# A change to a kernel

A Trainium2 kernel in raw Bass. Each change is traced through the code before it is run; then its result is given, and at the end why.

## The inputs

From the reference program:

~~~python
kernel_name = 'mk_seq_postln_d1_jaxref_r8_49c300'
~~~

The reference program's inputs, by name, type and shape:

~~~text
L0_attn_x: float32 [32, 256, 128]
L0_attn_wq: float32 [128, 128]
L0_attn_wk: float32 [128, 128]
L0_attn_wv: float32 [128, 128]
L0_attn_wo: float32 [128, 128]
L0_attn_bo: float32 [128]
L0_ffn_w1_w: float32 [512, 128]
L0_ffn_w1_s: float32 [512]
L0_ffn_w2_w: float32 [512, 128]
L0_ffn_w2_s: float32 [512]
L0_ffn_h1_w: float32 [512, 512]
L0_ffn_h1_s: float32 [512]
L0_ffn_h2_w: float32 [512, 512]
L0_ffn_h2_s: float32 [512]
L0_ffn_w3_w: float32 [128, 512]
L0_ffn_w3_s: float32 [128]
~~~

## The kernel

This version passes the check below. Parts that the changes do not touch are left out, as marked.

~~~python
from contextlib import ExitStack
import numpy as np
import concourse.bass as bass
from concourse import mybir
F32 = mybir.dt.float32
F32R = mybir.dt.float32r
BF16 = mybir.dt.bfloat16
ACT = mybir.ActivationFunctionType
ALU = mybir.AluOpType
AX_X = mybir.AxisListType.X
AX_XY = mybir.AxisListType.XY
P = 128
BATCH = 32
SEQ = 256
D = 128
HEADS = 16
DH = D // HEADS
BLK = SEQ // P
HALF = HEADS // 2
GROUP = 4
VCOLS = 32
# ... lines 22 to 24 left out
CB = CHUNK // P
CHUNKS = BATCH * SEQ // CHUNK
EPS = 1e-5
# ... lines 28 to 42 stand in the diff
def wait(eng, sem, value):
    if not isinstance(value, int) or value > 0:
        eng.wait_ge(sem, value)
def wait_apart(eng, sem, value, passed):
    wait(eng, sem, value)
# ... lines 48 to 56 stand in the diff
    return b * HEADS + before + 1
def live(index, count):
    return not isinstance(index, int) or 0 <= index < count
def drive(eng, step, first, loop_from, loop_to, last, unroll):
    for t in range(first, loop_from):
# ... lines 62 to 65 left out
    for t in range(loop_to, last + 1):
        step(t, t % 2)
class Carried:
    def __init__(self, nc, ctx):
        def sb(name, shape, dt=F32):
            return ctx.enter_context(nc.sbuf_tensor(name, shape, dt))
        def sem(name):
            return ctx.enter_context(nc.semaphore(name))
        self.id_sb = sb("id_sb", [P, P])
        self.minus_half = sb("minus_half", [P, CB])
        self.x_in = sb("x_in", [P, CB, D])
        self.x_parts = sb("x_parts", [P, 2, CHUNK], F32R)
# ... lines 78 to 82 left out
        self.res = [sb(f"res{i}", [P, BLK, D]) for i in range(2)]
# ... lines 84 to 92 left out
def norm_x1(nc, pool, b, par, carried, passed):
    mv = carried.meanvar[par]
    vareps, rstd = carried.vareps, carried.rstd
    wait_apart(pool, carried.stats_done, (b + 1) * BLK, passed)
    nc.gpsimd.tensor_scalar(vareps[:], mv[:, :, 1], EPS, None, ALU.add).then_inc(carried.eps_done, 1)
    wait(pool, carried.eps_done, b + 2)
    nc.gpsimd.tensor_tensor(rstd[:], vareps[:], carried.minus_half[:, 0:BLK], ALU.pow).then_inc(carried.rstd_done, 1)
    wait(pool, carried.rstd_done, b + 1)
    wait_apart(pool, carried.x1_stored, (b - 1) * DMA, passed)
    for a in range(BLK):
        ins = nc.gpsimd.tensor_scalar(carried.x1_sb[par][:, a, :], carried.res[par][:, a, :], mv[:, a, 0:1],
                                      rstd[:, a:a + 1], ALU.subtract, ALU.mult)
    ins.then_inc(carried.x1_done, 1)
def load_chunk(sp, x1_dram, c, dst, signal):
    for n in range(CHUNK // SEQ):
        sp.dma_start(dst[:, n * BLK:(n + 1) * BLK, :],
                     x1_dram.rearrange("(c n) p a d -> c p n a d", n=CHUNK // SEQ)[c, :, n, :, :]).then_inc(signal, DMA)
def attention(nc, wts, x, xT, wqT, wkT, wvT, woT, bo, qscale, ident, eye, corner, rows, x1_dram, qk_dram, raw_w, scales,
              carried):
    slope = slopes()
    with ExitStack() as ctx:
        def sb(name, shape, dt=F32):
            return ctx.enter_context(nc.sbuf_tensor(name, shape, dt))
        def sem(name):
            return ctx.enter_context(nc.semaphore(name))
# ... lines 118 to 124 stand in the diff
        bo_sb = sb("bo_sb", [P, D])
        qscale_sb = sb("qscale_sb", [P, D])
        eye_f = sb("eye_f", [P, 2, P])
# ... lines 128 to 134 stand in the diff
        xT_sb = [sb(f"xT_sb{i}", [P, SEQ]) for i in range(2)]
# ... lines 136 to 145 stand in the diff
        ones = sb("ones", [P, VCOLS])
        raw = sb("raw", [P, RAW_BUFS, HID])
        ps_a = [ctx.enter_context(nc.psum_tensor(f"ps_a{i}", [P, 512], F32)) for i in range(3)]
        ps_b = [ctx.enter_context(nc.psum_tensor(f"ps_b{i}", [P, 512], F32)) for i in range(2)]
        ps_o = ctx.enter_context(nc.psum_tensor("ps_o", [P, 2, SEQ], F32))
        ps_m = [ctx.enter_context(nc.psum_tensor(f"ps_m{i}", [P, 512], F32)) for i in range(2)]
        passed = {e: sem(f"passed_{e}") for e in ("sp", "dve", "pool")}
        qk_const_landed = sem("qk_const_landed")
        const_landed = sem("const_landed")
        const_set, wq_scaled = sem("const_set"), sem("wq_scaled")
        rows_landed = sem("rows_landed")
# ... lines 157 to 168 stand in the diff
        o_turned, recip_done, normed = sem("o_turned"), sem("recip_done"), sem("normed")
        oT_done, oT_copied = sem("oT_done"), sem("oT_copied")
        wo_done, res_done = sem("wo_done"), sem("res_done")
# ... lines 172 to 176 left out
        for (hi, lo), src in zip(wts, raw_w):
            kt, n = src.shape[1:]
            for a in range(0, kt, HID // n):
                pieces.append(tuple(w[:, a:a + HID // n, :] for w in (hi, lo, src)))
# ... lines 181 to 189 left out
        STEPS = dict(first=-2, loop_from=3, loop_to=BATCH - 3, last=BATCH + 1, unroll=2)
        FIRST = STEPS["first"]
        block = ctx.enter_context(nc.Block())
        @block.sync
        def _(sp):
            sp.dma_start(xT_sb[0][:], xT[0]).then_inc(xT_landed, DMA)
            for dst, src in ((wq_sb, wqT), (qscale_sb, qscale), (wk_sb, wkT)):
                sp.dma_start(dst[:], src).then_inc(qk_const_landed, DMA)
            sp.dma_start(rows_sb, rows).then_inc(rows_landed, DMA)
            for dst, src in ((eye_f, eye), (corner_f, corner), (id_sb, ident), (wv_sb, wvT), (wo_sb, woT), (bo_sb, bo)):
                sp.dma_start(dst[:], src).then_inc(const_landed, DMA)
            sp.wait_ge(xT_landed, DMA)
            sp.dma_start(xT_sb[1][:], xT[1]).then_inc(xT_landed, DMA)
            sp.dma_start(x_sb[0][:], x[0].rearrange("(a p) d -> p a d", p=P)).then_inc(x_landed, DMA)
            def stack(b, par, hf):
# ... lines 205 to 232 stand in the diff
                    max_rows(t, s, 1)
                if live(t - 3, BATCH):
                    wait_apart(sp, x1_done, t - 2, passed["sp"])
# ... lines 236 to 247 stand in the diff
                        sp.wait_ge(rows_laid[s], 2)
                    stack(t + 2, s, 0)
                if live(t + 1, BATCH):
                    max_rows(t + 1, 1 - s, 0)
                if live(t + 1, BATCH) and live(t, BATCH):
                    wait_apart(sp, xb_done, t, passed["sp"])
                    wait_apart(sp, x_landed, (t + 1) * DMA, passed["sp"])
                    sp.dma_start(x_sb[1 - s][:], x[t + 1].rearrange("(a p) d -> p a d", p=P)).then_inc(x_landed, DMA)
                if isinstance(t, int) and t == BATCH - 2:
# ... lines 257 to 260 left out
                if isinstance(t, int) and t == BATCH:
# ... lines 262 to 266 left out
        def _(pe):
# ... lines 268 to 272 left out
            def score_exp(b, par, k, kb):
                h = k ^ 1
                g, j = h % GROUPS, h // GROUPS
                rows_of = slice(g * TILE, g * TILE + KB)
                pe.matmul(ps_b[k % 2][:, kb * SEQ:(kb + 1) * SEQ], k_stack[par][rows_of, j, kb * P:(kb + 1) * P],
                          q_stack[par][rows_of, j, :], start=(kb == 0), stop=False, skip_group_check=True)
            def add_corner(ps, g, turned, sub):
                rows_of = slice(g * TILE, (g + 1) * TILE)
                out = ps[:].rearrange("p (b c) -> p b c", c=P)[:, 0:4:3, sub * TILE:(sub + 1) * TILE]
                return pe.matmul(out, eye_sb[rows_of, sub, :], corner_sb[rows_of, 2 * turned + sub, :, :], start=False,
                                 stop=True, skip_group_check=True)
            def scores(t, s, k):
                in_a, in_b = live(t + 1, BATCH), live(t, BATCH)
                if in_a:
                    if k % HALF == 0:
                        wait(pe, stacked[k // HALF], (t + 2) * GROUPS * DMA)
# ... lines 289 to 295 stand in the diff
                        score_max(t + 1, 1 - s, k, half)
                    if in_b:
                        score_exp(t, s, k, half)
                for sub in range(2):
                    if in_a:
                        mm_a = add_corner(ps_a[A_BANK[k]], k % GROUPS, 0, sub)
                    if in_b:
                        mm_b = add_corner(ps_b[k % 2], (k ^ 1) % GROUPS, 1, sub)
                if in_a:
                    mm_a.then_inc(scores_a, 1)
                if in_b:
                    mm_b.then_inc(scores_b, 1)
# ... lines 308 to 332 stand in the diff
                    pe.wait_ge(const_set, 2)
                if isinstance(t, int) and t == BATCH:
                    pe.wait_ge(carried.xin_landed, CHUNK // SEQ * DMA)
                    pe.wait_ge(max_done, BATCH * HEADS)
                    for a in range(CB):
                        mm = pe.transpose(ps_a[0][:, a * P:(a + 1) * P], carried.x_in[:, a, :], id_sb[:])
# ... lines 339 to 392 stand in the diff
            pe.wait_ge(lo_marked, 1)
            pe.wait_ge(exp_done, BATCH * HEADS)
# ... lines 395 to 415 stand in the diff
                        h = k ^ 1
                        wait(act, scores_b, t * HEADS + k + 1)
                        if k % GROUP == 0:
# ... lines 419 to 449 stand in the diff
                            nc.scalar.activation(pieces[n][0], raw_piece(n), ACT.Copy).then_inc(raw_hi, 1)
                    if isinstance(t, int) and t == FIRST and k == 15:
                        lay_rows(1)
# ... lines 453 to 456 left out
        def _(dve):
            def lay_rows(i):
                nc.vector.tensor_copy(qk_stack[i][:, 0, :, :], rows_sb[:, 0, :].unsqueeze(1).broadcast_to([P, HG, SEQ])
                                      ).then_inc(rows_laid[i], 1)
            def lay_constants():
# ... lines 462 to 479 stand in the diff
                    dve.wait_ge(carried.x_hi, 1)
                    nc.vector.tensor_tensor(carried.x_parts[:, 1, :], ps_a[0][:], carried.x_parts[:, 0, :].bitcast(F32),
                                            ALU.subtract).then_inc(carried.x_lo, 1)
                    dve.wait_ge(lo_seen, N_PIECES)
                    nc.vector.tensor_scalar(has_lo[:], lo_max[:], 0.0, None, ALU.not_equal).then_inc(lo_marked, 1)
                for k in range(HEADS):
                    if live(t + 1, BATCH):
                        if k % HALF == 0:
                            wait(dve, mT_done, (t + 1) * 2 + k // HALF - 1)
                        wait_apart(dve, scores_a, (t + 1) * HEADS + k + 1, passed["dve"])
# ... lines 490 to 498 stand in the diff
                        nc.vector.tensor_tensor(res[s][:].rearrange("p a d -> p (a d)"), ps_m[1][:, 0:BLK * D],
                                                xb_sb[s][:].rearrange("p a d -> p (a d)"), ALU.add).then_inc(res_done, 1)
# ... lines 501 to 518 stand in the diff
                            dve.wait_ge(raw_hi, n + 1)
                            nc.vector.tensor_tensor(lo, raw_piece(n), hi.bitcast(F32), ALU.subtract).then_inc(raw_split, 1)
                        for n in pieces_of(t, k - 3):
# ... lines 522 to 524 left out
                    if isinstance(t, int) and t == FIRST and k == 0:
                        lay_rows(0)
                    if isinstance(t, int) and t == FIRST and k == 7:
                        lay_constants()
                    if isinstance(t, int) and t == FIRST and k == 15:
                        lay_rows(1)
            dve.wait_ge(qk_const_landed, N_QK_CONST * DMA)
            nc.vector.tensor_tensor(wqs_sb[:], wq_sb[:], qscale_sb[:], ALU.mult).then_inc(wq_scaled, 1)
# ... lines 533 to 537 left out
        def _(pool):
            for i in range(2):
                nc.gpsimd.memset(v_aug[i][:, :, :, DH + 1:VCOLS], 0.0).then_inc(v_laid, 1)
                nc.gpsimd.memset(v_aug[i][:, :, :, DH:DH + 1], 1.0).then_inc(v_laid, 1)
# ... lines 542 to 561 stand in the diff
    with ExitStack() as ctx:
        def sb(name, shape, dt=F32):
            return ctx.enter_context(nc.sbuf_tensor(name, shape, dt))
        def sem(name):
            return ctx.enter_context(nc.semaphore(name))
        id_sb, minus_half, sc, sc3, x_in = carried.id_sb, carried.minus_half, carried.sc, carried.sc3, carried.x_in
        xh, xl = (carried.x_parts[:, i, :] for i in range(2))
        xin_landed, xT_done, x_hi, x_lo = carried.xin_landed, carried.xT_done, carried.x_hi, carried.x_lo
        x_res = sb("x_res", [P, CB, D])
# ... lines 571 to 577 left out
        res = sb("res_f", [P, CB, D])
# ... lines 579 to 585 left out
        ps_y = ctx.enter_context(nc.psum_tensor("ps_y", [P, 512], F32))
        ps_x = ctx.enter_context(nc.psum_tensor("ps_x", [P, 512], F32))
        passed = {e: sem(f"passed2_{e}") for e in ("sp", "dve", "pool")}
# ... lines 589 to 594 left out
        res_done, bn_done, stats_done = sem("res2_done"), sem("bn2_done"), sem("stats2_done")
# ... lines 596 to 603 left out
        def _(sp):
            def step(c, s):
                if live(c - 1, CHUNKS):
                    wait_apart(sp, res_done, c - 1, passed["sp"])
                    load_chunk(sp, x1_dram, c - 1, x_res, xres_landed)
                if live(c - 2, CHUNKS):
                    wait_apart(sp, out_done, c - 1, passed["sp"])
                    for n in range(NB):
                        sp.dma_start(out_c[c - 2, :, n, :, :], y_out[:, n * BLK:(n + 1) * BLK, :]).then_inc(out_stored, DMA)
                if live(c + 3, CHUNKS):
                    wait_apart(sp, xT_done, c + 3, passed["sp"])
# ... lines 615 to 626 left out
        def _(pe):
            def product(ps, o, wh, wl, ah, al, kt, ready=None):
                for k in range(kt):
# ... lines 630 to 636 left out
                    mm = pe.matmul(ps[:], w_hi, a_lo, start=False, stop=(k == kt - 1))
                return mm
            def step(c, s, lows):
# ... lines 640 to 644 left out
                if live(c - 1, CHUNKS):
                    wait(pe, res_done, c - 1)
# ... lines 647 to 656 left out
                if live(c + 2, CHUNKS):
                    wait(pe, xin_landed, (c + 3) * NB * DMA)
                    wait(pe, x_lo, c + 2)
                    for a in range(CB):
                        mm = pe.transpose(ps_x[:, a * P:(a + 1) * P], x_in[:, a, :], id_sb[:])
                    mm.then_inc(xT_done, 1)
                if live(c - 1, CHUNKS):
                    wait(pe, y_copied, c)
                    for a in range(CB):
                        mm = pe.transpose(ps_y[:, a * P:(a + 1) * P], y_sb[:, a * P:(a + 1) * P], id_sb[:])
                    mm.then_inc(y_turned, 1)
# ... lines 668 to 683 left out
        def _(act):
# ... lines 685 to 693 left out
            def step(c, s):
                if live(c, CHUNKS):
                    gelus(c, 0, l2_done, g2h, (l3_done, c * KT), (g3_lo, (c - 1) * KT), gelu2_done)
                for o in range(KT):
# ... lines 698 to 702 left out
                    if o == 1 and live(c - 1, CHUNKS):
                        wait(act, l4_done, c)
                        wait(act, y_turned, c - 1)
                        nc.scalar.activation(y_sb[:], ps_y[:], ACT.Copy, scale=sc3[:, 0:1]).then_inc(y_copied, 1)
                if live(c + 2, CHUNKS):
                    wait(act, xT_done, c + 3)
                    wait(act, up_in, (c + 2) * KT)
                    nc.scalar.activation(xh, ps_x[:], ACT.Copy).then_inc(x_hi, 1)
# ... lines 711 to 715 left out
        def _(dve):
            def lows(c, hi, lo, done, signal):
                for o in range(KT):
                    wait(dve, done, c * KT + o + 1)
                    nc.vector.tensor_tensor(lo[:, o, :], gelu_f[:, o, :], hi[:, o, :].bitcast(F32),
                                            ALU.subtract).then_inc(signal, 1)
            def normalise(c):
                wait(dve, rstd_done, c + 1)
                wait(dve, out_stored, c * NB * DMA)
                wait_apart(dve, stats_done, (c + 1) * CB, passed["dve"])
                for a in range(CB):
                    ins = nc.vector.tensor_scalar(y_out[:, a, :], res[:, a, :], meanvar[:, a, 0:1],
                                                  rstd[:, a:a + 1], ALU.subtract, ALU.mult)
                ins.then_inc(out_done, 1)
            def step(c, s):
# ... lines 731 to 734 left out
                if live(c + 1, CHUNKS):
# ... lines 736 to 744 left out
                    for i in range(KT + 1):
# ... lines 746 to 749 left out
                        if i > 0:
                            wait(dve, g1_hi, n)
                            nc.vector.tensor_tensor(g1l[:, i - 1, :], gate_f[:, i - 1, :], g1h[:, i - 1, :].bitcast(F32),
                                                    ALU.subtract).then_inc(g1_lo, 1)
                if live(c + 2, CHUNKS):
                    wait(dve, x_hi, c + 3)
                    nc.vector.tensor_tensor(xl, ps_x[:], xh.bitcast(F32), ALU.subtract).then_inc(x_lo, 1)
                if live(c - 1, CHUNKS):
# ... lines 758 to 760 left out
                    nc.vector.tensor_tensor(res[:].rearrange("p a d -> p (a d)"), ps_y[:],
                                            x_res[:].rearrange("p a d -> p (a d)"), ALU.add).then_inc(res_done, 1)
                if live(c, CHUNKS):
                    lows(c, g3h, g3l, gelu3_done, g3_lo)
                if live(c - 1, CHUNKS):
                    wait(dve, res_done, c)
                    for a in range(CB):
                        nc.vector.bn_stats(bn6[:, a, :], res[:, a, :]).then_inc(bn_done, 1)
                    wait_apart(dve, bn_done, c * CB, passed["dve"])
# ... lines 770 to 773 left out
            normalise(CHUNKS - 1)
        @block.gpsimd
        def _(pool):
            norm_x1(nc, pool, BATCH - 1, (BATCH - 1) % 2, carried, passed["pool"])
            def step(c, s):
                if live(c - 1, CHUNKS):
                    wait(pool, out_done, c - 1)
                    wait_apart(pool, stats_done, c * CB, passed["pool"])
                    nc.gpsimd.tensor_scalar(vareps[:], meanvar[:, :, 1], EPS, None, ALU.add).then_inc(eps_done, 1)
                    wait(pool, eps_done, c)
                    nc.gpsimd.tensor_tensor(rstd[:], vareps[:], minus_half[:], ALU.pow).then_inc(rstd_done, 1)
# ... lines 785 to 791 stand in the diff
            wts.append(tuple(ctx.enter_context(nc.sbuf_tensor(f"{name}_{part}", [P, kt, n], F32R)) for part in ("hi", "lo")))
        scales = [a[n] for n in ("w1_s", "w2_s", "h1_s", "h2_s", "w3_s")]
        carried = Carried(nc, ctx)
        raw_w = [a[n].rearrange("(k p) n -> p k n", p=P) for n in ("w1T", "w2T", "h1T", "h2T", "w3T")]
        attention(nc, wts, a["x"], a["xT"], a["wqT"], a["wkT"], a["wvT"], a["woT"], a["bo"], a["qscale"], a["ident"],
                  a["eye"], a["corner"], a["rows"], x1_dram, qk_dram, raw_w, scales, carried)
        ffn(nc, wts, x1_dram, out, carried)
def bias_rows():
    pos = np.arange(SEQ, dtype=np.float32)
    sub = np.arange(SEQ) // TILE
    first = (sub < 2).astype(np.float32)
    second = 1.0 - first
    sign_first = np.array([-1.0, 1.0, 1.0, 1.0], np.float32)[sub]
    sign_second = np.array([-1.0, -1.0, -1.0, 1.0], np.float32)[sub]
    pairs = [(first * pos, sign_first), (second * pos, sign_second), (-first, sign_first * pos), (-second, sign_second * pos)]
    rows = np.zeros((P, 2, SEQ), np.float32)
    for g in range(GROUPS):
        for r, (query, key) in enumerate(pairs):
            rows[g * TILE + STACK + r, 0], rows[g * TILE + STACK + r, 1] = query, key
        rows[g * TILE + MROW:g * TILE + KB, 1] = 1.0
    return rows
def shape_constants():
    i = np.arange(TILE, dtype=np.float32)
    above = -2.0 * np.maximum(i[None, :] - i[:, None], 0.0)
    corner = np.zeros((GROUPS, TILE, 2, 2, TILE), np.float32)
    corner[:, :, 0, 0], corner[:, :, 0, 1] = above, above.T
    corner[:, :, 1, 0], corner[:, :, 1, 1] = above.T, above
    eye = np.eye(P, dtype=np.float32).reshape(2, TILE, P).transpose(1, 0, 2)
    qscale = np.tile(1.0 / (np.array(slopes()).reshape(HG, GROUPS).T.reshape(-1) * np.sqrt(float(DH))), DH).astype(np.float32)
    return {
        "qscale": np.broadcast_to(qscale, (P, D)),
        "ident": np.eye(P, dtype=np.float32),
        "eye": np.concatenate([eye] * GROUPS, 0),
# ... lines 825 to 830 stand in the diff
    import concourse.bacc as bacc
    from concourse.bass_utils import run_bass_kernel_spmd
# ... lines 833 to 840 stand in the diff
        **shape_constants(),
    }
    nc = bacc.Bacc("TRN2", target_bir_lowering=False, num_devices=1)
    arrays, operands = {}, {}
    for name, value in laid.items():
        value = np.ascontiguousarray(value)
        arrays[f"in_{name}"] = value
        operands[name] = nc.dram_tensor(f"in_{name}", value.shape, mybir.dt.from_np(value.dtype), kind="ExternalInput").ap()
    out = nc.dram_tensor("out_0", (BATCH, SEQ, D), F32, kind="ExternalOutput").ap()
# ... lines 850 to 852 left out
~~~

## The check

Each version is built for the chip and then run in the instruction-level simulator with its race detector on. The run must end, and the outputs must be finite and agree with the reference within bounds. A version can fail by a data race, a semaphore race, a deadlock, NaN or inf, wrong values, a read of memory that it has not written, or a refusal by the build. The simulator fills memory that was never written with NaN and refuses most reads of bytes that still belong to an earlier tile.

## Change 1, to the kernel above

~~~diff
--- before.py
+++ after.py
@@ -28,15 +28,20 @@
 RAW_BUFS = 4
 N_PIECES = 11
 DMA = 16
-STACK = 3 * DH
+PARTS = 3
+TERMS = 6
+STACK = TERMS * DH
 GROUPS = 2
 TILE = P // GROUPS
 HG = HEADS // GROUPS
 HH = HG // 2
-KA = 33
+KA = STACK + 4
 MROW = KA
-KB = KA + 2
-QH, QL, KH, KL = range(4)
+KB = KA + PARTS
+OCOLS = VCOLS // 2
+SLOTS = BLK * HEADS
+SPILLS = (("q", slice(0, 3), (0, 1, 2)), ("q", slice(3, 5), (0, 1)), ("q", slice(5, 6), (0,)),
+          ("k", slice(0, 3), 0), ("k", slice(3, 5), 1), ("k", slice(5, 6), 2))
 def slopes():
     start = 2.0 ** (-2.0 ** (-(np.log2(HEADS) - 3)))
     return [float(np.float32(start * start ** i)) for i in range(HEADS)]
@@ -48,9 +53,10 @@
     if not isinstance(value, int):
         eng.sem_inc(passed, 1)
 PV_AT = (5, 9, 13)
-PE_AT = {"last pv": 1, "turn max 1": 1, "wo": 1, "qk": 5, "turn o 0": 5, "turn max 0": 9, "turn o 1": 9, "v": 13, "turn norm": 13}
-ACT_AT = {"max hi 1": 1, "copy o 1": 2, "qk hi": 6, "max hi 0": 9, "copy o 0": 10, "v": 13, "oT": 14}
-DVE_AT = {"max lo 1": 2, "res": 3, "stats": 4, "qk lo": 6, "norm": (7, 11), "max lo 0": 10}
+LAST_PV = 1
+def packed(h):
+    j, g = divmod(h, GROUP)
+    return j // 2 * HALF + g * 2 + j % 2
 A_BANK = [1 if h == 3 else (h - 4) % HEADS % 3 for h in range(HEADS)]
 def a_released(b, h):
     before = [g for g in range(h - HEADS, h) if A_BANK[g % HEADS] == A_BANK[h]][-1]
@@ -118,7 +124,6 @@
         id_sb, res, meanvar, x1_sb, lo_max, has_lo = (carried.id_sb, carried.res, carried.meanvar, carried.x1_sb,
                                                       carried.lo_max, carried.has_lo)
         rows_sb = carried.x_in.rearrange("p a d -> p (a d)").rearrange("p (n t) -> p n t", n=2)
-        qk_sb = carried.x_parts.rearrange("p n (b t) -> p (n b) t", b=2)
         stats_done, x1_done, x1_stored = carried.stats_done, carried.x1_done, carried.x1_stored
         wq_sb, wk_sb, wv_sb, wo_sb = (sb(n, [P, D]) for n in ("wq_sb", "wk_sb", "wv_sb", "wo_sb"))
         wqs_sb = sb("wqs_sb", [P, D])
@@ -128,7 +133,9 @@
         eye_sb = sb("eye_sb", [P, 2, P], BF16)
         corner_f = sb("corner_f", [P, 4, TILE])
         corner_sb = sb("corner_sb", [P, 4, BLK, TILE], BF16)
-        qk_stack = [sb(f"qk_stack{i}", [P, 2, HG, SEQ], F32R) for i in range(2)]
+        qk_sb = sb("qk_sb", [P, PARTS, 2, SEQ], BF16)
+        qk_rest = sb("qk_rest", [P, 2, SEQ])
+        qk_stack = [sb(f"qk_stack{i}", [P, 2, HG, SEQ], BF16) for i in range(2)]
         q_stack, k_stack = ([tile[:, n, :, :] for tile in qk_stack] for n in range(2))
         probs = sb("probs", [P, HALF, BLK * SEQ])
         v_aug = [sb(f"v_aug{i}", [P, BLK, HEADS, VCOLS]) for i in range(2)]
@@ -136,10 +143,10 @@
         x_sb = [sb(f"x_sb{i}", [P, BLK, D]) for i in range(2)]
         xb_sb = [sb(f"xb_sb{i}", [P, BLK, D]) for i in range(2)]
         negmax = sb("negmax", [P, 2, GROUPS, HH, BLK])
-        mrow_hi = [sb(f"mrow_hi{i}", [BLK * HALF, P], F32R) for i in range(2)]
-        mrow_lo = [sb(f"mrow_lo{i}", [BLK * HALF, P], F32R) for i in range(2)]
-        o_sb = sb("o_sb", [P, HEADS // GROUP, SEQ])
-        recip = sb("recip", [P, BLK, HEADS])
+        mrow = [[sb(f"mrow{i}_{r}", [BLK * HALF, P], BF16) for r in range(PARTS)] for i in range(2)]
+        mrest = [sb(f"mrest{i}", [BLK * HALF, P]) for i in range(2)]
+        o_sb = sb("o_sb", [P, 2, SEQ])
+        recip = sb("recip", [P, SLOTS])
         o_norm = sb("o_norm", [P, BLK, D])
         oT_sb = sb("oT_sb", [P, SEQ])
         bn6 = sb("bn6", [P, BLK, 6])
@@ -157,12 +164,14 @@
         rows_laid = [sem(f"rows_laid{i}") for i in range(2)]
         v_laid = sem("v_laid")
         xT_landed, x_landed = sem("xT_landed"), sem("x_landed")
-        qk_done, qk_hi, qk_lo = sem("qk_done"), sem("qk_hi"), sem("qk_lo")
+        qk_done, qk_first, qk_left = sem("qk_done"), sem("qk_first"), sem("qk_left")
+        qk_second, qk_split = sem("qk_second"), sem("qk_split")
         spilled = sem("spilled")
         stacked = [sem(f"stacked{i}") for i in range(2)]
         v_done, v_copied = sem("v_done"), sem("v_copied")
         scores_a, max_done = sem("scores_a"), sem("max_done")
-        mT_done, m_hi, m_lo = sem("mT_done"), sem("m_hi"), sem("m_lo")
+        mT_done, m_first, m_left = sem("mT_done"), sem("m_first"), sem("m_left")
+        m_second, m_split = sem("m_second"), sem("m_split")
         m_landed = [sem(f"m_landed{i}") for i in range(2)]
         scores_b, exp_done = sem("scores_b"), sem("exp_done")
         pv_done, o_copied = sem("pv_done"), sem("o_copied")
@@ -205,28 +214,32 @@
                 half = slice(hf * HH * SEQ, (hf + 1) * HH * SEQ)
                 src = qk_dram[par].rearrange("n r d (g j) t -> g (r d) n (j t)", g=GROUPS)
                 for g in range(GROUPS):
-                    dst = qk_stack[par][g * TILE:g * TILE + STACK, :, :, :].bitcast(F32).rearrange("p n j t -> p n (j t)")
+                    dst = qk_stack[par][g * TILE:g * TILE + STACK, :, :, :].rearrange("p n j t -> p n (j t)")
                     sp.dma_start(dst[:, :, half], src[g, :, :, half]).then_inc(stacked[hf], DMA)
             def spill(par):
-                src = qk_sb.bitcast(F32)
-                flat = qk_dram[par].rearrange("n r d h t -> (d h) (n r) t")
-                sp.dma_start(flat[:, 1:5, :], src).then_inc(spilled, DMA)
-                sp.dma_start(flat[:, 0:6:5, :], src[:, QH:KL:KH, :]).then_inc(spilled, DMA)
+                for side, slots, part in SPILLS:
+                    n = "qk".index(side)
+                    dst = qk_dram[par, n].rearrange("r d h t -> (d h) r t")[:, slots, :]
+                    if isinstance(part, tuple):
+                        src = qk_sb[:, 0:len(part), n, :]
+                    else:
+                        src = qk_sb[:, part, n, :].unsqueeze(1).broadcast_to([P, slots.stop - slots.start, SEQ])
+                    sp.dma_start(dst, src).then_inc(spilled, DMA)
             def max_rows(b, par, hf):
-                wait_apart(sp, m_lo, b * 2 + hf + 1, passed["sp"])
-                for r, src in enumerate((mrow_hi[hf], mrow_lo[hf])):
+                wait_apart(sp, m_split, b * 2 + hf + 1, passed["sp"])
+                for r in range(PARTS):
                     for g in range(GROUPS):
                         row = g * TILE + MROW + r
                         dst = q_stack[par][row:row + 1, hf * HH:(hf + 1) * HH, :]
-                        sp.dma_start(dst.bitcast(F32).rearrange("p h (b q) -> p (h b) q", b=BLK),
-                                     src[g * HH * BLK:(g + 1) * HH * BLK, :].bitcast(F32)).then_inc(m_landed[hf], DMA)
+                        sp.dma_start(dst.rearrange("p h (b q) -> p (h b) q", b=BLK),
+                                     mrow[hf][r][g * HH * BLK:(g + 1) * HH * BLK, :]).then_inc(m_landed[hf], DMA)
             def step(t, s):
                 if live(t, BATCH) and live(t + 2, BATCH):
                     wait_apart(sp, v_done, t + 1, passed["sp"])
                     wait_apart(sp, xT_landed, (t + 2) * DMA, passed["sp"])
                     sp.dma_start(xT_sb[s][:], xT[t + 2]).then_inc(xT_landed, DMA)
                 if live(t + 1, BATCH):
-                    wait_apart(sp, spilled, (t + 2) * 2 * DMA, passed["sp"])
+                    wait_apart(sp, spilled, (t + 2) * len(SPILLS) * DMA, passed["sp"])
                     wait_apart(sp, scores_b, t * HEADS, passed["sp"])
                     stack(t + 1, 1 - s, 1)
                 if live(t, BATCH):
@@ -236,12 +249,12 @@
                     wait_apart(sp, x1_stored, (t - 3) * DMA, passed["sp"])
                     sp.dma_start(x1_dram[t - 3], x1_sb[1 - s][:]).then_inc(x1_stored, DMA)
                 if live(t + 2, BATCH):
-                    wait_apart(sp, qk_lo, t + 3, passed["sp"])
+                    wait_apart(sp, qk_split, t + 3, passed["sp"])
                     if live(t, BATCH):
                         wait_apart(sp, stacked[0], (t + 1) * GROUPS * DMA, passed["sp"])
                         wait_apart(sp, stacked[1], (t + 1) * GROUPS * DMA, passed["sp"])
                     spill(s)
-                    wait_apart(sp, spilled, (t + 3) * 2 * DMA, passed["sp"])
+                    wait_apart(sp, spilled, (t + 3) * len(SPILLS) * DMA, passed["sp"])
                     if live(t, BATCH):
                         wait_apart(sp, scores_b, t * HEADS + HALF, passed["sp"])
                     if isinstance(t, int) and t < 0:
@@ -289,7 +302,7 @@
                     wait(pe, max_done, a_released(t + 1, k))
                 if in_b:
                     if k % HALF == 0:
-                        wait(pe, m_landed[k // HALF], (t + 1) * 2 * GROUPS * DMA)
+                        wait(pe, m_landed[k // HALF], (t + 1) * PARTS * GROUPS * DMA)
                     wait(pe, exp_done, t * HEADS + k - 1)
                 for half in range(BLK):
                     if in_a:
@@ -308,25 +321,26 @@
             def pv(b, par, j):
                 if j == 0:
                     wait(pe, v_copied, b + 1)
+                    wait(pe, o_copied, b)
                 wait(pe, exp_done, b * HEADS + GROUP * (j + 1))
-                if j % 2 == 0:
-                    wait(pe, o_copied, b * 2 + j // 2)
+                pack, side = divmod(j, 2)
+                v_flat = v_aug[par].rearrange("p b h c -> p b (h c)")
                 for kb in range(BLK):
                     for g in range(GROUP):
                         h = j * GROUP + g
-                        mm = pe.matmul(ps_o[VCOLS * g:VCOLS * (g + 1), j % 2, :],
-                                       v_aug[par][:, kb, h, :], probs[:, h % HALF, kb * SEQ:(kb + 1) * SEQ],
-                                       start=(kb == 0), stop=(kb == BLK - 1), skip_group_check=True)
+                        first = packed(h) * VCOLS - side * OCOLS
+                        mm = pe.matmul(ps_o[VCOLS * g:VCOLS * (g + 1), pack, :],
+                                       v_flat[:, kb, first:first + VCOLS], probs[:, h % HALF, kb * SEQ:(kb + 1) * SEQ],
+                                       start=(side == 0 and kb == 0), stop=(side == 1 and kb == BLK - 1),
+                                       skip_group_check=True)
                 mm.then_inc(pv_done, 1)
-            def turn_max(b, hf):
+            def turn_max(ps, b, hf):
                 wait(pe, max_done, b * HEADS + (hf + 1) * HALF)
-                pe.transpose(ps_m[0][0:BLK * HALF, 0:P], negmax[:, hf, :, :, :].rearrange("p g h a -> p (g h a)"),
+                pe.transpose(ps[0:BLK * HALF, 0:P], negmax[:, hf, :, :, :].rearrange("p g h a -> p (g h a)"),
                              id_sb[:]).then_inc(mT_done, 1)
-            def turn_o(b, qb):
-                wait(pe, o_copied, b * 2 + 2)
-                for j in range(HEADS // GROUP):
-                    mm = pe.transpose(ps_m[1][:, j * P:(j + 1) * P], o_sb[:, j, qb * P:(qb + 1) * P], id_sb[:])
-                mm.then_inc(o_turned, 1)
+            def project(t, s, n, w):
+                return pe.matmul(ps_m[0][:, n * SEQ:(n + 1) * SEQ], w[:], xT_sb[s][:], start=True, stop=True,
+                                 skip_group_check=True)
             def step(t, s):
                 if isinstance(t, int) and t == FIRST + 1:
                     pe.wait_ge(const_landed, N_CONST * DMA)
@@ -339,54 +353,53 @@
                     mm.then_inc(carried.xT_done, 1)
                 for k in range(HEADS):
                     scores(t, s, k)
-                    if k == PE_AT["turn max 1"] and live(t, BATCH):
-                        wait(pe, v_copied, t + 1)
-                        turn_max(t, 1)
-                    if k == PE_AT["wo"] and live(t - 2, BATCH):
+                    if k == 1 and live(t, BATCH):
+                        wait(pe, qk_left, min(t + 2, BATCH) if isinstance(t, int) else t + 2)
+                        turn_max(ps_m[0], t, 1)
+                    if k == 1 and live(t - 2, BATCH):
                         wait(pe, oT_copied, t - 1)
                         for qb in range(BLK):
                             mm = pe.matmul(ps_m[1][:, qb * D:(qb + 1) * D], oT_sb[:, qb * P:(qb + 1) * P], wo_sb[:],
                                            start=True, stop=True)
                         mm.then_inc(wo_done, 1)
-                    if k == PE_AT["qk"] and live(t + 2, BATCH):
+                    if k == 5 and live(t - 1, BATCH):
+                        wait(pe, o_copied, t)
+                        wait(pe, res_done, t - 1)
+                        for qb in range(BLK):
+                            for j in range(2):
+                                mm = pe.transpose(ps_m[1][:, (qb * 2 + j) * P:(qb * 2 + j + 1) * P],
+                                                  o_sb[:, j, qb * P:(qb + 1) * P], id_sb[:])
+                        mm.then_inc(o_turned, 1)
+                    if k == 5 and live(t + 2, BATCH):
                         wait(pe, xT_landed, (t + 3) * DMA)
                         if live(t, BATCH):
-                            wait(pe, m_lo, t * 2 + 2)
+                            wait(pe, m_left, t * 2 + 2)
                         else:
-                            wait(pe, qk_lo, t + 2)
+                            wait(pe, qk_left, t + 2)
                         if isinstance(t, int) and t == FIRST:
                             pe.wait_ge(wq_scaled, 1)
-                        for n, w in enumerate((wqs_sb, wk_sb)):
-                            mm = pe.matmul(ps_m[0][:, n * SEQ:(n + 1) * SEQ], w[:], xT_sb[s][:], start=True, stop=True)
-                        mm.then_inc(qk_done, 1)
-                    if k == PE_AT["turn o 0"] and live(t - 1, BATCH):
-                        if live(t - 2, BATCH):
-                            wait(pe, res_done, t - 1)
-                        turn_o(t - 1, 0)
-                    if k == PE_AT["turn max 0"] and live(t + 1, BATCH):
-                        if live(t + 2, BATCH):
-                            wait(pe, qk_lo, t + 3)
-                        else:
-                            wait(pe, m_lo, t * 2 + 2)
-                        turn_max(t + 1, 0)
-                    if k == PE_AT["turn o 1"] and live(t - 1, BATCH):
-                        wait(pe, normed, (t - 1) * 2 + 1)
-                        turn_o(t - 1, 1)
-                    if k == PE_AT["v"] and live(t + 1, BATCH):
+                        project(t, s, 0, wqs_sb)
+                    if k == 9 and live(t + 1, BATCH):
+                        wait(pe, normed, t)
+                        turn_max(ps_m[1], t + 1, 0)
                         wait(pe, xT_landed, (t + 2) * DMA)
-                        wait(pe, m_lo, (t + 1) * 2 + 1)
                         for tb in range(BLK):
-                            mm = pe.matmul(ps_m[0][:, tb * D:(tb + 1) * D], xT_sb[1 - s][:, tb * P:(tb + 1) * P], wv_sb[:],
-                                           start=True, stop=True)
+                            mm = pe.matmul(ps_m[1][:, SEQ + tb * D:SEQ + (tb + 1) * D], xT_sb[1 - s][:, tb * P:(tb + 1) * P],
+                                           wv_sb[:], start=True, stop=True, skip_group_check=True)
                         mm.then_inc(v_done, 1)
-                    if k == PE_AT["turn norm"] and live(t - 1, BATCH):
-                        wait(pe, normed, (t - 1) * 2 + 2)
+                    if k == 13 and live(t - 1, BATCH):
+                        wait(pe, normed, t)
+                        if live(t + 1, BATCH):
+                            wait(pe, v_copied, t + 2)
+                            wait(pe, m_left, (t + 1) * 2 + 1)
                         for qb in range(BLK):
                             mm = pe.transpose(ps_m[1][:, qb * P:(qb + 1) * P], o_norm[:, qb, :], id_sb[:])
                         mm.then_inc(oT_done, 1)
+                    if k == 13 and live(t + 2, BATCH):
+                        project(t, s, 1, wk_sb).then_inc(qk_done, 1)
                     if k in PV_AT and live(t, BATCH):
                         pv(t, s, PV_AT.index(k))
-                    if k == PE_AT["last pv"] and live(t - 1, BATCH):
+                    if k == LAST_PV and live(t - 1, BATCH):
                         pv(t - 1, 1 - s, 3)
             drive(pe, step, **STEPS)
             pe.wait_ge(ones_set, 1)
@@ -395,21 +408,16 @@
             pe.matmul(ps_b[0][0:VCOLS, 0:N_PIECES], ones[:], has_lo[:], start=True, stop=True).then_inc(lo_counted, 1)
         @block.scalar
         def _(act):
-            def max_hi(b, hf):
+            def max_first(ps, b, hf):
                 wait(act, mT_done, b * 2 + hf + 1)
-                wait(act, m_landed[hf], b * 2 * GROUPS * DMA)
-                nc.scalar.activation(mrow_hi[hf][:], ps_m[0][0:BLK * HALF, 0:P], ACT.Copy).then_inc(m_hi, 1)
-            def copy_o(b, hf):
-                wait(act, pv_done, b * 4 + hf * 2 + 2)
-                wait(act, o_turned, b * 2)
-                nc.scalar.activation(o_sb[:, 2 * hf:2 * hf + 2, :], ps_o[:], ACT.Copy).then_inc(o_copied, 1)
+                wait(act, m_landed[hf], b * PARTS * GROUPS * DMA)
+                nc.scalar.activation(mrow[hf][0][:], ps[0:BLK * HALF, 0:P], ACT.Copy).then_inc(m_first, 1)
             def lay_rows(i):
                 nc.scalar.activation(qk_stack[i][:, 1, :, :], rows_sb[:, 1, :].unsqueeze(1).broadcast_to([P, HG, SEQ]),
                                      ACT.Copy).then_inc(rows_laid[i], 1)
             def step(t, s):
                 if isinstance(t, int) and t == BATCH:
                     act.wait_ge(carried.xT_done, 1)
-                    act.wait_ge(spilled, BATCH * 2 * DMA)
                     nc.scalar.activation(carried.x_parts[:, 0, :], ps_a[0][:], ACT.Copy).then_inc(carried.x_hi, 1)
                 for k in range(HEADS):
                     if live(t, BATCH):
@@ -419,31 +427,30 @@
                             wait(act, pv_done, t * 4 + k // GROUP - 1)
                         nc.scalar.activation(probs[:, h % HALF, :], ps_b[k % 2][:], ACT.Exp,
                                              scale=slope[h]).then_inc(exp_done, 1)
-                    if k == ACT_AT["max hi 1"] and live(t, BATCH):
-                        max_hi(t, 1)
-                    if k == ACT_AT["copy o 1"] and live(t - 1, BATCH):
-                        copy_o(t - 1, 1)
-                    if k == ACT_AT["qk hi"] and live(t + 2, BATCH):
-                        wait(act, qk_done, t + 3)
-                        wait(act, spilled, (t + 2) * 2 * DMA)
-                        nc.scalar.activation(qk_sb[:, QH:KL:KH, :], ps_m[0][:].rearrange("p (n t) -> p n t", n=2),
-                                             ACT.Copy).then_inc(qk_hi, 1)
-                    if k == ACT_AT["max hi 0"] and live(t + 1, BATCH):
-                        max_hi(t + 1, 0)
-                    if k == ACT_AT["copy o 0"] and live(t, BATCH):
-                        copy_o(t, 0)
-                    if k == ACT_AT["v"] and live(t + 1, BATCH):
+                    if k == 1 and live(t, BATCH):
+                        max_first(ps_m[0], t, 1)
+                    if k == 2 and live(t - 1, BATCH):
+                        wait(act, pv_done, t * 4)
+                        wait(act, o_turned, t - 1)
+                        nc.scalar.activation(o_sb[:], ps_o[:], ACT.Copy).then_inc(o_copied, 1)
+                    if k == 9 and live(t + 1, BATCH):
+                        max_first(ps_m[1], t + 1, 0)
                         wait(act, v_done, t + 2)
                         wait(act, pv_done, t * 4)
                         if isinstance(t, int) and t < 1:
                             act.wait_ge(v_laid, 4)
                         nc.scalar.activation(v_aug[1 - s][:, :, :, 0:DH],
-                                             ps_m[0][:, 0:BLK * D].rearrange("p (a h d) -> p a h d", a=BLK, d=DH),
+                                             ps_m[1][:, SEQ:SEQ + BLK * D].rearrange("p (a h d) -> p a h d", a=BLK, d=DH),
                                              ACT.Copy).then_inc(v_copied, 1)
-                    if k == ACT_AT["oT"] and live(t - 1, BATCH):
+                    if k == 13 and live(t - 1, BATCH):
                         wait(act, oT_done, t)
                         wait(act, wo_done, t - 1)
                         nc.scalar.activation(oT_sb[:], ps_m[1][:, 0:SEQ], ACT.Copy).then_inc(oT_copied, 1)
+                    if k == 13 and live(t + 2, BATCH):
+                        wait(act, qk_done, t + 3)
+                        wait(act, spilled, (t + 2) * len(SPILLS) * DMA)
+                        nc.scalar.activation(qk_sb[:, 0, :, :], ps_m[0][:].rearrange("p (n t) -> p n t", n=2),
+                                             ACT.Copy).then_inc(qk_first, 1)
                     if isinstance(t, int):
                         for n in pieces_of(t, k):
                             act.wait_ge(raw_landed[n % RAW_BUFS], (n // RAW_BUFS + 1) * DMA)
@@ -462,18 +469,19 @@
                 dve.wait_ge(const_landed, N_CONST * DMA)
                 nc.vector.tensor_copy(eye_sb[:], eye_f[:]).then_inc(const_set, 1)
                 nc.vector.tensor_copy(corner_sb[:], corner_f[:].unsqueeze(2).broadcast_to([P, 4, BLK, TILE])).then_inc(const_set, 1)
-            def max_lo(b, hf):
-                wait(dve, m_hi, b * 2 + hf + 1)
-                nc.vector.tensor_tensor(mrow_lo[hf][:], ps_m[0][0:BLK * HALF, 0:P], mrow_hi[hf][:].bitcast(F32),
-                                        ALU.subtract).then_inc(m_lo, 1)
-            def normalise(b, qb):
-                quad = ps_m[1][:].rearrange("p (h c) -> p h c", c=VCOLS)
-                wait(dve, o_turned, b * 2 + qb + 1)
-                nc.vector.reciprocal(recip[:, qb, :], quad[:, :, DH]).then_inc(recip_done, 1)
+            def max_left(ps, b, hf):
+                wait(dve, m_first, b * 2 + hf + 1)
+                wait(dve, m_split, b * 2 + hf - 1)
+                nc.vector.tensor_tensor(mrest[hf][:], ps[0:BLK * HALF, 0:P], mrow[hf][0][:],
+                                        ALU.subtract).then_inc(m_left, 1)
+            def normalise(b):
+                packs = ps_m[1][:].rearrange("p (i c) -> p i c", c=OCOLS)
+                wait(dve, o_turned, b + 1)
+                nc.vector.reciprocal(recip[:], packs[:, :, DH]).then_inc(recip_done, 1)
                 wait(dve, oT_done, b)
-                wait(dve, recip_done, b * 2 + qb + 1)
-                nc.vector.tensor_tensor(o_norm[:, qb, :].rearrange("p (h d) -> p h d", d=DH), quad[:, :, 0:DH],
-                                        recip[:, qb, :].unsqueeze(2).broadcast_to([P, HEADS, DH]),
+                wait(dve, recip_done, b + 1)
+                nc.vector.tensor_tensor(o_norm[:].rearrange("p a (h d) -> p (a h) d", d=DH), packs[:, :, 0:DH],
+                                        recip[:].unsqueeze(2).broadcast_to([P, SLOTS, DH]),
                                         ALU.mult).then_inc(normed, 1)
             def step(t, s):
                 if isinstance(t, int) and t == BATCH:
@@ -490,9 +498,9 @@
                         nc.vector.tensor_reduce(negmax[:, k // HALF, k % GROUPS, k % HALF // GROUPS, :],
                                                 ps_a[A_BANK[k]][:].rearrange("p (b k) -> p b k", b=BLK),
                                                 AX_X, ALU.max, negate=True).then_inc(max_done, 1)
-                    if k == DVE_AT["max lo 1"] and live(t, BATCH):
-                        max_lo(t, 1)
-                    if k == DVE_AT["res"] and live(t - 2, BATCH):
+                    if k == 1 and live(t, BATCH):
+                        max_left(ps_m[0], t, 1)
+                    if k == 1 and live(t - 2, BATCH):
                         wait(dve, wo_done, t - 1)
                         wait(dve, xb_done, t - 1)
                         wait(dve, x1_done, t - 3)
@@ -501,18 +509,19 @@
                         wait(dve, res_done, t - 1)
                         for a in range(BLK):
                             nc.vector.bn_stats(bn6[:, a, :], res[s][:, a, :]).then_inc(bn_done, 1)
-                    if k == DVE_AT["stats"] and live(t - 2, BATCH):
+                    if k == 2 and live(t - 2, BATCH):
                         wait_apart(dve, bn_done, (t - 1) * BLK, passed["dve"])
                         for a in range(BLK):
                             nc.vector.bn_aggr(meanvar[s][:, a, :], bn6[:, a, :]).then_inc(stats_done, 1)
-                    if k == DVE_AT["qk lo"] and live(t + 2, BATCH):
-                        wait(dve, qk_hi, t + 3)
-                        nc.vector.tensor_tensor(qk_sb[:, QL:KL + 1:KH, :], ps_m[0][:].rearrange("p (n t) -> p n t", n=2),
-                                                qk_sb[:, QH:KL:KH, :].bitcast(F32), ALU.subtract).then_inc(qk_lo, 1)
-                    if k in DVE_AT["norm"] and live(t - 1, BATCH):
-                        normalise(t - 1, DVE_AT["norm"].index(k))
-                    if k == DVE_AT["max lo 0"] and live(t + 1, BATCH):
-                        max_lo(t + 1, 0)
+                    if k == 5 and live(t - 1, BATCH):
+                        normalise(t - 1)
+                    if k == 9 and live(t + 1, BATCH):
+                        max_left(ps_m[1], t + 1, 0)
+                    if k == 14 and live(t + 2, BATCH):
+                        wait(dve, qk_first, t + 3)
+                        wait(dve, qk_split, t + 2)
+                        nc.vector.tensor_tensor(qk_rest[:], ps_m[0][:].rearrange("p (n t) -> p n t", n=2),
+                                                qk_sb[:, 0, :, :], ALU.subtract).then_inc(qk_left, 1)
                     if isinstance(t, int):
                         for n in pieces_of(t, k - 1):
                             hi, lo, _ = pieces[n]
@@ -542,20 +551,37 @@
             nc.gpsimd.memset(carried.minus_half[:], -0.5).then_inc(carried.eps_done, 1)
             nc.gpsimd.memset(ones[:], 1.0).then_inc(ones_set, 1)
             bo_b = bo_sb[:].unsqueeze(1).broadcast_to([P, BLK, D])
+            def split_max(b, hf):
+                wait(pool, m_left, b * 2 + hf + 1)
+                wait_apart(pool, m_landed[hf], b * PARTS * GROUPS * DMA, passed["pool"])
+                nc.gpsimd.tensor_copy(mrow[hf][1][:], mrest[hf][:]).then_inc(m_second, 1)
+                wait(pool, m_second, b * 2 + hf + 1)
+                nc.gpsimd.tensor_tensor(mrow[hf][2][:], mrest[hf][:], mrow[hf][1][:], ALU.subtract).then_inc(m_split, 1)
             def step(t, s):
                 if isinstance(t, int):
                     for n in pieces_of(t, None):
                         if n >= RAW_BUFS:
                             pool.wait_ge(raw_split, n - RAW_BUFS + 1)
                         nc.gpsimd.dma_start(raw_piece(n), pieces[n][2]).then_inc(raw_landed[n % RAW_BUFS], DMA)
+                if live(t, BATCH):
+                    split_max(t, 1)
+                if live(t - 2, BATCH - 1):
+                    norm_x1(nc, pool, t - 2, s, carried, passed["pool"])
+                if live(t + 1, BATCH):
+                    split_max(t + 1, 0)
                 if live(t - 1, BATCH):
                     if isinstance(t, int) and t == 1:
                         pool.wait_ge(const_landed, N_CONST * DMA)
                     wait(pool, x_landed, t * DMA)
                     wait(pool, res_done, t - 2)
                     nc.gpsimd.tensor_tensor(xb_sb[1 - s][:], x_sb[1 - s][:], bo_b, ALU.add).then_inc(xb_done, 1)
-                if live(t - 2, BATCH - 1):
-                    norm_x1(nc, pool, t - 2, s, carried, passed["pool"])
+                if live(t + 2, BATCH):
+                    wait(pool, qk_left, t + 3)
+                    wait_apart(pool, spilled, (t + 2) * len(SPILLS) * DMA, passed["pool"])
+                    nc.gpsimd.tensor_copy(qk_sb[:, 1, :, :], qk_rest[:]).then_inc(qk_second, 1)
+                    wait(pool, qk_second, t + 3)
+                    nc.gpsimd.tensor_tensor(qk_sb[:, 2, :, :], qk_rest[:], qk_sb[:, 1, :, :],
+                                            ALU.subtract).then_inc(qk_split, 1)
             drive(pool, step, **STEPS)
 def ffn(nc, wts, x1_dram, out, carried):
     (w1h, w1l), (w2h, w2l), (h1h, h1l), (h2h, h2l), (w3h, w3l) = wts
@@ -785,7 +811,7 @@
             drive(pool, step, **STEPS)
 def build(nc, a, out):
     x1_dram = nc.dram_tensor("x1_scratch", [BATCH, P, BLK, D], F32, kind="Internal").ap()
-    qk_dram = nc.dram_tensor("qk_scratch", [2, 2, 3, DH, HEADS, SEQ], F32, kind="Internal").ap()
+    qk_dram = nc.dram_tensor("qk_scratch", [2, 2, TERMS, DH, HEADS, SEQ], BF16, kind="Internal").ap()
     with ExitStack() as ctx:
         wts = []
         for name, kt, n in (("w1", 1, HID), ("w2", 1, HID), ("h1", KT, HID), ("h2", KT, HID), ("w3", KT, D)):
@@ -825,6 +851,9 @@
         "corner": corner.reshape(P, 2, 2, TILE),
         "rows": bias_rows(),
     }
+def by_slot(w):
+    order = sorted(range(HEADS), key=packed)
+    return w.T.reshape(D, HEADS, DH)[:, order].reshape(D, D)
 def by_feature(w):
     return w.reshape(HG, GROUPS, DH, D).transpose(2, 1, 0, 3).reshape(D, D).T
 def kernel(**inputs):
@@ -833,8 +862,8 @@
     x = inputs["L0_attn_x"]
     laid = {
         "x": x, "xT": x.transpose(0, 2, 1),
-        "wqT": by_feature(inputs["L0_attn_wq"]), "wkT": by_feature(inputs["L0_attn_wk"]), "wvT": inputs["L0_attn_wv"].T,
-        "woT": inputs["L0_attn_wo"].T, "bo": np.broadcast_to(inputs["L0_attn_bo"], (P, D)),
+        "wqT": by_feature(inputs["L0_attn_wq"]), "wkT": by_feature(inputs["L0_attn_wk"]), "wvT": by_slot(inputs["L0_attn_wv"]),
+        "woT": by_slot(inputs["L0_attn_wo"].T).T, "bo": np.broadcast_to(inputs["L0_attn_bo"], (P, D)),
         "w1T": inputs["L0_ffn_w1_w"].T, "w2T": inputs["L0_ffn_w2_w"].T, "h1T": inputs["L0_ffn_h1_w"].T,
         "h2T": inputs["L0_ffn_h2_w"].T, "w3T": inputs["L0_ffn_w3_w"].T,
         **{f"{n}_s": inputs[f"L0_ffn_{n}_s"].reshape(-1, P).T for n in ("w1", "w2", "h1", "h2", "w3")},
~~~

### Trace

1. Hunks in order.
- Constants: `PARTS = 3`, `TERMS = 6`, STACK 48, KA = MROW = 52, KB 55, OCOLS 16, SLOTS 32, `SPILLS`, `packed`.
- Buffers: `qk_sb` becomes its own BF16 tile [P,3,2,256]; new `qk_rest`, `mrest`; `qk_stack`, `mrow` BF16; `o_sb` [P,2,256].
- Semaphores: `qk_first/left/second/split`, `m_first/left/second/split`.
- SP: six spill DMAs, six max-row DMAs per half, new counts.
- PE: `pv` packs two groups into one `ps_o` half; q at k=5 and k at k=13 into `ps_m[0]`; max 0 and v move to `ps_m[1]`.
- ACT: one `o_sb` copy at k=2; v copy at k=9; qk copy at k=13.
- DVE: `max_left`, one `normalise`, `qk_rest`.
- Pool: `split_max` and the qk split; reordered.
- DRAM scratch BF16; host `by_slot`.

2. Stack rows. TILE is 64; rows 0-47 hold terms, 48-51 bias, 52-54 max parts, and 55 ≤ 64. The pairs are (q0,q1,q2)·k0, (q0,q1)·k1, q0·k2, six terms. Positions up to 255 are exact in bf16. DMA dtypes are BF16 on both sides, so no cast is asked of SP. The broadcast is on the source, which the Trainium skill, "DMA: Bandwidth & Descriptors", allows to repeat.

3. `pv` values. For h = 4j+g, `packed` = pack·8 + 2g + side. Side 0 reads columns slot·32..+32: v, one, zeros. Side 1 starts 16 earlier, in the zero columns 16-31 of the previous slot, then v, one, zeros; slot is odd, so `first` ≥ 16. Partition 32g + 16·side + c of half `pack` lands at position pack·8+2g+side after the transpose, matching `by_slot` for wv and wo.

4. Do the two packs of the `ps_o` bank clear each other's bits? j=0 starts, j=1 accumulates, j=2 starts (clears bits, keeps data), j=3 accumulates. Pack 0 is finished before j=2. Overwrite of the bank: `wait(pe, o_copied, b)` at j=0. The copy waits `pv_done ≥ 4t` and `o_turned ≥ t-1`. This closes.

5. `ps_m[0]`. k=1 transpose waits `qk_left ≥ t+2`, the DVE read for batch t+1 (count batch+1). For t=31, min(33,32)=32, reachable. k=5 q projection waits `m_left ≥ 2t+2`, raised by `max_left(t,1)`, which follows ACT's `m_first`. k=13 uses `start=True` on columns 256-511; q data stays. ACT reads after `qk_done`, DVE after `qk_first`. For t=-2,-1 the wait is `qk_left ≥ t+2` = 0, 1. No overlap found.

6. `ps_m[1]` writes. k=1 `wo` waits `oT_copied ≥ t-1`. k=5 waits `res_done ≥ t-1`. k=9 waits `normed ≥ t`. k=13 waits `normed`, `v_copied ≥ t+2`, `m_left ≥ 2t+3`. At t=-1, k=9 no wait applies and nothing precedes. At t=0, k=9, `normed ≥ 0` is skipped and k=13 of t=-1 and t=0 is not live. Are the t=-1 readers of `ps_m[1]` covered? PE at t=0, k=0 waits `m_landed[0] ≥ 96`, which follows `m_split`, `m_left`: DVE's read is covered. PE at t=0, k=5 `pv` j=0 waits `v_copied ≥ 1`: ACT's read is covered. At t=1, k=5 the transposes for batch 0 overwrite the bank written at t=0, k=9: `m_landed[0] ≥ 192` at k=0 covers DVE; `v_copied ≥ 2` is awaited only in `pv` at k=5, after the transposes. The transposes wait `o_copied ≥ 1`, raised by an ACT instruction at t=1, k=2, later in ACT's queue than the v copy of t=0; also `exp_done` waits on later ACT work. The page "PSUM — Partial Sum Buffer" states that ScalarE's queue is strict FIFO; the read is taken as covered by that.

7. Inside k=9. PE issues `turn_max(ps_m[1], t + 1, 0)`, whose transpose writes partitions 0-15, columns 0-127, with `.then_inc(mT_done, 1)`. It then waits only `xT_landed ≥ (t+2)·16`, already met at k=5 of step t-1 (`(t + 3) * DMA`), and issues two matmuls to `ps_m[1][:, 256:512]`, all 128 partitions, same 2 KiB bank. ACT's `max_first` waits `mT_done ≥ 2(t+1)+1` and `m_landed[0]`, then reads `ps[0:16, 0:128]`. The `wait(act, v_done, t + 2)` stands after `max_first`, not before. The removed `wait(pe, m_lo, (t + 1) * 2 + 1)` ordered v after those reads; nothing replaces it. At t=-1: `mT_done` reaches 1, ACT has no exp work and `m_landed` wait 0 is skipped, so ACT reads quadrant 0 of the bank while PE runs two fp32 matmuls into quadrant 0. The PSUM page states that a different address in the same bank × quadrant still collides. No semaphore orders the pair in either direction, on any trip.

8. Same bank, readers. DVE's `max_left(ps_m[1], ...)` waits `m_first` and `m_split` only. After `m_first`, ACT proceeds to the v copy from columns 256-511 of that bank with no wait on `m_left`. That is ACT read against DVE read in quadrant 0, which the same page counts as a collision; DVE's read is also unordered against the v matmuls.

9. Deadlock question on SP and Pool. SP step t waits `qk_split ≥ t+3`, produced at the end of Pool step t after DVE k=14. Next SP issues `stack(t+2, s, 0)` and `max_rows(t+1, ·, 0)`; PE needs `m_landed[0]` at k=0 of t+1 and `stacked[0]` there too; neither is needed in step t. `stack(t+1, ·, 1)` at SP's step start serves PE k=8; its waits `spilled ≥ (t+2)·96` and `scores_b ≥ 16t` come from step t-1. `max_rows(t,s,1)` needs `m_split ≥ 2t+2` from k=1 and serves k=8. Pool order: split(t,1), norm (DVE k=2), split(t+1,0) (k=9), xb, qk split (k=14). xb for batch t-1 is used by DVE at t+1, k=1. SP's late `xb_done ≥ t` is met by then. No cycle appears.

10. SBUF reuse. `mrow[hf][0]` waits `m_landed[hf] ≥ 96b`; parts 1, 2 wait the same on Pool. `mrest[hf]` waits `m_split ≥ 2b+hf-1`, the previous batch's split. `qk_sb` parts wait `spilled ≥ (t+2)·96`; `qk_rest` waits `qk_split ≥ t+2`. `recip` is rewritten after `o_turned`, which follows PE's earlier `normed` wait. The removed `spilled` wait at t=BATCH guarded the alias with `x_parts`, which is gone. Pool operands are all SBUF.

11. Space. `qk_stack` shrinks by 16 KiB per partition; additions are about 6 KiB. The definition of `score_max` and `N_CONST` is left out.

12. Weighing. Values, counts and space hold. The unordered pair of step 7 exists on every schedule from t=-1, k=9 and ranks first; step 8 follows in the same step. The bytes are disjoint, so a detector that tracked bytes only would let it through; by the bank × quadrant rule the forecast is a PSUM bank conflict on `ps_m[1]`.

Verdict before the run: it fails with a data race (chance of passing: 17 in 100).

### Result

The version failed with a data race.

~~~text
PsumBankConflict: PSUM bank conflict (core 0): Activation READ(ps_m1) and the earlier PE WRITE(ps_m1) both use PSUM bank 7, partitions 0-31, and nothing orders them: the earlier instruction is PE instruction #46 and engine Activation is only synchronized with PE instructions through #44.
Prior Instruction I-561 :  PE Matmult out=[dt.float32@ps_m1_set+384:[[512, 128], [1, 128]]] in=[dt.float32@wv_sb_set:[[128, 128], [1, 128]], dt.float32@xT_sb0_set+128:[[256, 128], [1, 128]]] start_tensor_calc=True stop_tensor_calc=True tile_size=(128, 128) tile_position=(0, 0)  update:S[v_done]++1
Current Instruction I-2509 : ACT Activation wait:S[mT_done]>=1 out=[dt.bfloat16@mrow0_0_set:[[128, 16], [1, 128]]] in=[dt.float32@ps_m1_set:[[512, 16], [1, 128]], 0, 1, 0] func=ActivationFunctionType.Copy  update:S[m_first]++1
~~~

## Trying a fix

Step 7 found it: PE #46 is the v matmul into `ps_m1` from column 384, while ACT's `mT_done` wait covers only the transpose, #44. ACT must also wait for `v_done`; step 8's ACT and DVE reads need an order too. Copying v before `max_first` supplies both.

~~~diff
--- before.py
+++ after.py
@@ -435,5 +435,4 @@
                         nc.scalar.activation(o_sb[:], ps_o[:], ACT.Copy).then_inc(o_copied, 1)
                     if k == 9 and live(t + 1, BATCH):
-                        max_first(ps_m[1], t + 1, 0)
                         wait(act, v_done, t + 2)
                         wait(act, pv_done, t * 4)
@@ -443,4 +442,5 @@
                                              ps_m[1][:, SEQ:SEQ + BLK * D].rearrange("p (a h d) -> p a h d", a=BLK, d=DH),
                                              ACT.Copy).then_inc(v_copied, 1)
+                        max_first(ps_m[1], t + 1, 0)
                     if k == 13 and live(t - 1, BATCH):
                         wait(act, oT_done, t)
~~~

Both ACT reads now follow `v_done`, which comes after the transpose and both v matmuls. DVE's `max_left` waits for `m_first`, now raised after the v copy, so the two readers are apart. PE's k=9 needs nothing from ACT's k=9, so no cycle arises, and no count or space changes. The risk left is a second fault that this early stop hid, in the left-out lines or in another hand-over of `ps_m1`. Chance of passing: 81 in 100.

The patched version passed the check.

The run confirms that ACT's late wait on `v_done` was the fault, and the patched version was not run on a chip. The patch cures it: both ACT reads follow every PE write of k=9 into the bank, and DVE's read follows the v copy through ACT's queue order. The overlap of the max read with the v matmuls is given up. Step 8's pair was not tested alone.

## Why change 1 failed

The rule is from the Trainium skill, "PSUM — Partial Sum Buffer": two engines on one bank × 32-partition quadrant collide even at disjoint columns, reads against reads included. By that page, an overlap on a chip raises `PSUM_COLLISION` and gives the reader mostly wrong data (not run).

Before the change, `wait(pe, m_lo, (t + 1) * 2 + 1)` held the v matmuls behind ACT's and DVE's reads of the turned maxima, so the v copy came after them too.

The trace in hindsight. Step 7 decided it, naming the pair, the trip t=-1 and the removed `m_lo` wait. One phrase is false: step 6, "At t=-1, k=9 no wait applies"; `turn_max` waits `max_done ≥ 8` and the v matmuls `xT_landed ≥ 16`. Only the `normed` wait is skipped, and the finding is unaffected. Step 12's doubt about a bytes-only detector is settled: the message checks bank and quadrant. The second fault, step 8, is closed in the patched version because `m_first` is raised after the v copy in ACT's queue. That closure rests on the same ScalarE FIFO order as step 6.

To carry over. When two PE results are moved into disjoint columns of one PSUM bank, check that each reader in another engine is ordered after the PE writes issued into that bank × quadrant before it, by its own wait or, as in the patch, by an earlier wait in its engine's queue, and that later PE writes there wait for the reader. Check too that ACT and DVE reads of the same bank × quadrant are ordered against each other.
